# A change to a kernel

A Trainium2 kernel in raw Bass. Each change is traced through the code before it is run; then its result is given, and at the end why.

## The inputs

From the reference program:

~~~python
kernel_name = 'mk_gnn_resnorm_d4_gnn_r16_1344f4'
~~~

The reference program's inputs, by name, type and shape:

~~~text
x: float32 [3125, 128]
src: int32 [53125]
dst: int32 [53125]
edge_attr_32: float32 [53125, 32]
edge_attr_32_n2: float32 [53125, 32]
edge_type_16: int32 [53125]
edge_type_8: int32 [53125]
L0_gnn_W1: float32 [4, 128, 128]
L0_gnn_b1: float32 [4, 128]
L0_gnn_W2: float32 [4, 128, 128]
L0_gnn_b2: float32 [4, 128]
L1_gnn_W: float32 [8, 128, 128]
L1_gnn_root: float32 [128, 128]
L1_gnn_bias: float32 [128]
L2_gnn_weight: float32 [8, 128, 128]
L2_gnn_comp: float32 [16, 8]
L2_gnn_attn_w1: float32 [320, 128]
L2_gnn_attn_b1: float32 [128]
L2_gnn_attn_w2: float32 [128, 1]
L2_gnn_attn_b2: float32 [1]
L2_gnn_update: float32 [128, 128]
L3_gnn_W: float32 [8, 128, 128]
L3_gnn_bias_term: float32 [8, 128]
L3_gnn_gate_weight: float32 [8, 128, 1]
L3_gnn_gate_bias: float32 [8, 1]
L3_gnn_loop_weight: float32 [128, 128]
~~~

## The kernel

This version passes the check below. Parts that the changes do not touch are left out, as marked.

~~~python
import concourse.bass as bass
from concourse import mybir
from contextlib import ExitStack
F32 = mybir.dt.float32
BF16 = mybir.dt.bfloat16
I32 = mybir.dt.int32
I16 = mybir.dt.int16
ALU = mybir.AluOpType
ACT = mybir.ActivationFunctionType
AXX = mybir.AxisListType.X
P = 128
N = 3125
# ... lines 13 to 15 left out
BLOCKS = -(-N // P)
NP = BLOCKS * P
LASTN = N - (BLOCKS - 1) * P
TILES = -(-E // P)
STEPS = TILES + BLOCKS - 1
TQ, TC = 104, 4
LAYERS = 4
F = 16
SMALL = 13
TW = TC * P
R1, R2, R3, BASES = 8, 16, 8, 8
EPS = 1e-5
G, NB = 6, 3
SPT = G * NB
TURNS = -(-STEPS // SPT)
LASTG, LASTNB = 4, 2
WSTEPS = TURNS * SPT
GROUPS = (TURNS - 1) * NB + LASTNB
WAITS, PLACES, WROW = SPT, SPT + 6, 2 * SPT + 8
SIZES = (4, 4, 4, 5)
PARTS_AT = (0, 4, 8, 12)
TPT = sum(SIZES)
AHEAD_T = 3
RING, RW = AHEAD_T * TPT, D + 16
# ... lines 40 to 45 stand in the diff
FB = 16
NA = -(-N // (2 * FB)) * 2 * FB
FBLOCKS = NA // FB
FG, FNB = 5, 5
FIT = -(-(TILES + FBLOCKS - 1) // (FG * FNB))
FSTEPS = FIT * FG * FNB
FH = -(-FSTEPS // 2)
FW = 2 * FH
AHEAD = FG * FNB
FROW = 32
FCOLS = BLOCKS * FB
PAIRS = FBLOCKS // 2
FSLOTS = 3
TURN = 4 * FSLOTS
COUNT_MAX = 255
COUNT_MASK = 1023
PARTS3 = 3
KB = 512
CH = -(-NA // KB)
QB = 5
NI = BLOCKS // QB
SLOTS = 3
USES = [len(range(s, QB, SLOTS)) for s in range(SLOTS)]
BANKS = 5
# ... lines 70 to 75 stand in the diff
assert FULLQ == TQ - 1
TAILN = NA - (BLOCKS - 1) * P
HALF = 2 * DE
class At:
    def __init__(self, k, r):
        self.k, self.r = k, r
    def plus(self, d):
        q, r = divmod(self.r + d, 3)
        return At(self.k + q if q else self.k, r)
    def num(self, mul=1, add=0):
        return self.k * (3 * mul) + (self.r * mul + add)
    def third(self, mul, add):
        return self.k * mul + add
    def exists(self):
        return not isinstance(self.k, int) or self.num() >= 0
    def last(self):
        return isinstance(self.k, int) and self.num() == TURNS - 1
def chunk(c):
    return min(KB, NA - c * KB)
def blocks_of(c):
    return -(-chunk(c) // P)
def gnn(nc, x, src, dst, ea1, ea2, et16, et8, g0w1, g0b1, g0w2, g0b2, g1w, g1root, g1bias,
        g2w, g2comp, g2aw1, g2ab1, g2aw2, g2ab2, g2upd, g3w, g3bias, g3gw, g3gb, g3loop, out):
    with ExitStack() as ctx:
# ... lines 100 to 104 left out
        def sem(name):
            return ctx.enter_context(nc.semaphore(name))
# ... lines 107 to 111 left out
        table3 = dram("table3", (NP * R3, D))
# ... lines 113 to 116 left out
        def carve(shape, dt=F32):
# ... lines 118 to 121 left out
            assert used[0] + words <= BLOCKS * NA // 2
# ... lines 123 to 137 left out
        assert R1 * TW <= SLOTS * SW
# ... lines 139 to 152 left out
        hot = carve([P, NB, G, P])
        un = carve([P, BLOCKS, D])
        bwd = big[0:TQ, hot_at:hot_at + R1 * TW].rearrange("q (r e) -> q r e", r=R1)
        assert hot_at + R1 * TW <= used[0]
# ... lines 157 to 167 left out
        tab = carve([P, (R1 + 1) * D + R3])
        tab2 = carve([P, (R2 + 1) * D])
        rows = carve([P, 3, D])
        b3row = carve([P, R3, D])
        gwrow = carve([P, R3, D])
        gbrow = carve([P, R3])
        gcon = carve([P, R3])
# ... lines 175 to 184 left out
        glog = carve([P, R3])
        gate = carve([P, R3])
        xT1 = carve([P, 3, D])
        xo = carve([P, 3, D])
        assert used[0] <= BLOCKS * NA // 2
# ... lines 190 to 207 left out
        edge_i = carve([1, 2, WSTEPS + SPT], I32)
        edge_f = carve([1, 2, WSTEPS + SPT])
# ... lines 210 to 226 left out
        assert 3 * QB * D + TILES <= NP
# ... lines 228 to 238 left out
        assert o0 + R1 * TW // 2 + 4 <= NP + PARTS3 * NP // 2
# ... lines 240 to 246 left out
        assert o3 + FW <= NP + PARTS3 * NP // 2
# ... lines 248 to 259 left out
        walk_i = sb("walk_i", [1, TURNS, WROW], I32)
        gwalk = sb("gwalk", [1, 2, WSTEPS], I16)
        ends_i = sb("ends_i", [1, P], I32)
        peak_row = sb("peak_row", [1, P + 1])
        peak_i = sb("peak_i", [1, 1], I32)
        peak = sb("peak", [P, 2])
        ends_f = sb("ends_f", [P, 1])
        node_io = sb("node_io", [P, P])
        node_rep = sb("node_rep", [P, P * FG // 2])
        node_iof = node_rep[:, :].bitcast(BF16).rearrange("p (n j) -> p n j", j=FG)
        node_iob = sb("node_iob", [P, P], BF16)
        sl_in = node_rep[:, 0:BASES * SL].rearrange("p (b o) -> p b o", b=BASES)
        sl_out, sl_tmp = (node_rep[:, at_:at_ + R2 * SL].rearrange("p (r o) -> p r o", r=R2)
                          for at_ in (BASES * SL, (BASES + R2) * SL))
        compb = sb("compb", [P, R2, BASES])
        tile_io = sb("tile_io", [P, TC])
        part_io = sb("part_io", [P, 1])
        tmax = sb("tmax", [P, 6, TC])
        tmax_i = sb("tmax_i", [P, 3, TC], I32)
        ident = sb("ident", [P, P])
        ones = sb("ones", [P, P])
        zerob = sb("zerob", [P, KB], BF16)
        epst = sb("epst", [P, 1])
# ... lines 283 to 288 stand in the diff
        dst_in = sem("dst_in")
        ids_in = sem("ids_in")
        x_in = sem("x_in")
        tab_in = sem("tab_in")
        small_in = sem("small_in")
        iota_set = sem("iota_set")
        setup_dve = sem("setup_dve")
        sel_ready = sem("sel_ready")
        walk_ps = sem("walk_ps")
        walk_set = sem("walk_set")
        gtable_set = sem("gtable_set")
        table0_set = [sem(f"table0_set{s}") for s in range(3)]
        group_free = sem("group_free")
        gidx_set = sem("gidx_set")
        msgs_in = [[sem(f"msgs_in{u}{c}") for c in range(len(SIZES))] for u in range(AHEAD_T)]
        tiles_in = sem("tiles_in")
        tiles_ps = sem("tiles_ps")
        tiles_set = sem("tiles_set")
        near_pads = sem("near_pads")
        near_in = sem("near_in")
        counting = sem("counting")
        carry_ready = sem("carry_ready")
        carry_ps = sem("carry_ps")
        added_ready = sem("added_ready")
        added_ps = sem("added_ps")
        weights_ready = sem("weights_ready")
        weights_ps = sem("weights_ps")
        weights_set = sem("weights_set")
# ... lines 317 to 322 stand in the diff
        zeroed = sem("zeroed")
        idx0_set = sem("idx0_set")
        idx_set = sem("idx_set")
        diag_set = sem("diag_set")
        splitting = sem("splitting")
        xc_in = [sem(f"xc_in{i}") for i in range(2)]
        joining = sem("joining")
        joined = sem("joined")
        ends_ps = sem("ends_ps")
        ends_set = sem("ends_set")
        peak_ps = sem("peak_ps")
        peak_set = sem("peak_set")
        x3_ready = sem("x3_ready")
        sum_ready = sem("sum_ready")
        xpad_set = sem("xpad_set")
        w_in = sem("w_in")
        wmat_in = sem("wmat_in")
        bias_in = sem("bias_in")
        xt_ps = sem("xt_ps")
        prep_ps = sem("prep_ps")
        prep_ready = sem("prep_ready")
        bs_set = sem("bs_set")
        off_set = sem("off_set")
# ... lines 346 to 351 left out
        ghot_ready = sem("ghot_ready")
# ... lines 353 to 362 left out
        xn_set = sem("xn_set")
        xT_ps = sem("xT_ps")
        xT_set = sem("xT_set")
        prod_full = [sem(f"prod_full{j}") for j in range(5)]
        prod_free = [sem(f"prod_free{j}") for j in range(5)]
# ... lines 368 to 376 left out
        tab_set = sem("tab_set")
# ... lines 378 to 439 left out
        def blocks_seen(ph, b, more=0):
            return b.num(1, (ph - 1) * BLOCKS + more)
# ... lines 442 to 445 left out
        def tiles_from(u, c):
            return u.num(TPT, PARTS_AT[c])
# ... lines 448 to 451 left out
        def _(sp):
# ... lines 453 to 485 left out
            def layers(general):
                for l in range(LAYERS):
                    if general:
# ... lines 489 to 514 left out
            sp.dma_start(tab[:, 0:R1 * D].rearrange("p (r o) -> p r o", r=R1), g1w.rearrange("r d o -> d r o")).then_inc(tab_in, 16)
            sp.dma_start(tab[:, R1 * D:(R1 + 1) * D], g1root).then_inc(tab_in, 16)
            sp.dma_start(rows[:, 0, :], g1bias.partition_broadcast(P)).then_inc(tab_in, 16)
# ... lines 518 to 532 left out
            def edges_from(a, at_, rows_, width):
                return bass.AP(a.tensor, a.offset + at_, [[TW, rows_], [1, width]])
# ... lines 535 to 555 left out
            sp.dma_start(tab[:, 0:R3 * D].rearrange("p (r o) -> p r o", r=R3), g3w.rearrange("r d o -> d r o")).then_inc(tab_in, 16)
            sp.dma_start(tab[:, R3 * D:(R3 + 1) * D], g3loop).then_inc(tab_in, 16)
# ... lines 558 to 566 left out
            def rows_with_features(b):
                hold(sp, xn_set, blocks_seen(1, b, 1))
                sp.dma_start(table0[bass.ds(b.num(P), P), :], xo[:, b.r, :]).then_inc(table0_set[b.r], 16)
                for j in range(4):
                    hold(sp, prod_free[j], blocks_seen(1, b, 1))
                sp.dma_start(rows2[bass.ds(b.num(P), P), :], stage[:, b.r, 0:R2 * D]).then_inc(stage_out[b.r], 16)
            over_blocks(rows_with_features)
            rows3 = table3.rearrange("(n r) w -> n (r w)", n=NP)
            def gated_rows(b):
                hold(sp, rows_set, blocks_seen(1, b, 1))
                sp.dma_start(rows3[bass.ds(b.num(P), P), :], stage[:, b.r, 0:R3 * D]).then_inc(stage_out[b.r], 16)
            over_blocks(gated_rows)
            def results(b):
# ... lines 580 to 582 left out
                else:
                    sp.dma_start(out[bass.ds(b.num(P), P), :], xo[:, b.r, :]).then_inc(out_done[b.r], 16)
# ... lines 585 to 591 left out
        def _(pool):
# ... lines 593 to 604 left out
            nc.gpsimd.iota(edge_i[0:1, 0, :], pattern=[[1, TURNS + 1], [0, SPT]], base=-1, channel_multiplier=0).then_inc(off_set, 1)
            nc.gpsimd.iota(edge_i[0:1, 1, :], pattern=[[1, TURNS + 1], [0, SPT]], base=1, channel_multiplier=0).then_inc(off_set, 1)
            pool.wait_ge(off_set, 2)
            nc.gpsimd.memset(edge_i[0:1, 0, STEPS - LASTG + SPT - G:WSTEPS], BLOCKS - 1).then_inc(off_set, 1)
# ... lines 609 to 612 left out
            nc.gpsimd.tensor_tensor(off_f[:, 0, :], bs_f[0:1, 0:STEPS], edge_f[:, 0, SPT - G:SPT - G + STEPS], ALU.subtract)
# ... lines 614 to 621 left out
            def weights_slice(l, q):
# ... lines 623 to 627 left out
                for b in range(BASES):
                    of_b = sl_in[:, b, :].unsqueeze(1).to_broadcast([P, R2, SL])
                    by = compb[:, :, b].unsqueeze(2).to_broadcast([P, R2, SL])
# ... lines 631 to 637 left out
            def general_gathers(z, idx, table, weight):
                pool.wait_ge(ggroup_free, z * GROUPS + NB)
                def body(t):
                    sizes = groups_of(t)
                    for c, n in enumerate(sizes):
                        ordinal = z * GROUPS + t.num(NB, c)
                        hold(pool, ggroup_free, ordinal + 1)
                        _, tile = nc.values_load_multi_w_load_instructions(
                            walk_i[0:1, bass.ds(t.num(), 1), PLACES + c * sizes[0]:PLACES + c * sizes[0] + n].rearrange("p i w -> p (i w)"),
# ... lines 647 to 657 left out
                        hold(pool, gmsgs_in[c], z * (16 * of_c) + t.num(16 * G, 16 * n))
                        if weight is None:
                            pool.sem_inc(gweighted, 1)
                        else:
                            for j in range(n):
                                last = nc.gpsimd.tensor_tensor(ring[:, c * G + j, 0:D], ring[:, c * G + j, 0:D],
                                                               weight[:, bass.ds(tile[j], 1)].to_broadcast([P, D]), ALU.mult)
                            last.then_inc(gweighted, 1)
                turns(pool, body)
            def gathers(ph, table, between=None):
                def body(u):
                    sizes = SIZES[0:2] if u.last() else SIZES
                    for c, n in enumerate(sizes):
                        at_start = isinstance(u.k, int) and u.num() < AHEAD_T
                        pool.wait_ge(gidx_set, (ph - 1) * CHUNKS + FIRST if at_start else u.num(len(SIZES), (ph - 1) * CHUNKS + c + 1))
# ... lines 673 to 678 left out
                    if between and isinstance(u.k, int) and u.num() == 0:
# ... lines 680 to 697 left out
            def passes(general):
# ... lines 699 to 701 left out
                for ph, table, idx, weight in ((1, table1, idx8, w1), (2, table2, tile16, w2), (3, table3, idx8, None)):
# ... lines 703 to 707 left out
                    if general:
# ... lines 709 to 733 left out
        def _(pe):
# ... lines 735 to 767 left out
            def load_row(t, lo, n, top):
                _, vals = nc.values_load_multi_w_load_instructions(
                    walk_i[0:1, bass.ds(t.num(), 1), lo:lo + n].rearrange("p i w -> p (i w)"), engines=[mybir.EngineType.PE],
# ... lines 771 to 800 left out
            def general_sums(z, nodes_first, degrees):
                def body(t):
                    sizes = groups_of(t)
                    blk = load_row(t, 0, sum(sizes), (BLOCKS - 1) * P)
                    for c, n in enumerate(sizes):
                        ordinal = z * GROUPS + t.num(NB, c)
                        pe.wait_ge(gweighted, ordinal + 1)
                        pe.wait_ge(ghot_ready, ordinal + 1)
                        for j in range(n):
                            at_ = blk[c * sizes[0] + j]
                            a, b = ring[:, c * G + j, 0:D], hot[:, c, j, :]
                            last = nc.tensor.matmul(acc[:, bass.ds(at_, P)], *((b, a) if nodes_first else (a, b)),
                                                    start=False, stop=True, skip_group_check=True)
                            if degrees:
                                last = nc.tensor.matmul(misc[:, bass.ds(at_ // P, 1)], hot[:, c, j, :], ones[:, 0:1],
# ... lines 816 to 938 left out
                            late(l, 4 * c, 4 * c + 4)
                            layer_rows(l, c)
                        late(l, 16, BLOCKS - 1)
                    else:
                        late(l, 0, BLOCKS - 1)
                    block_sums(l, range(4, CH), BLOCKS - 1, False).then_inc(sum_ready, 1)
                for c in range(CH):
                    layer_rows(LAYERS - 1, c)
            def first_products():
                def body(i):
                    def tp(q):
                        pe.wait_ge(xb_ready, seen(i, q) + 1)
                        pe.wait_ge(xTb_ready, seen(i, q) + 1)
                        o = (5 + q % 2) * KB
                        nc.tensor.transpose(acc[:, o:o + P], xb[:, q, :], ident[:, :]).then_inc(tp_full, 1)
                    tp(0)
                    for q in range(QB):
                        if q + 1 < QB:
                            tp(q + 1)
                        pe.wait_ge(xTb_ready, seen(i, q) + 3)
                        for j, (c0, c1) in enumerate(PRODUCTS1):
                            b = bank_of(q, j)
                            pe.wait_ge(bank_free[b], bank_use(i, q, j) + 1)
                            nc.tensor.matmul(acc[:, b * KB:b * KB + c1 - c0], xTb[:, q, :], tab[:, c0:c1],
                                             start=True, stop=True).then_inc(bank_full[b], 1)
                pe.wait_ge(tab_set, 1)
                nodes(pe, body)
                pe.wait_ge(xTb_ready, BLOCKS + 2)
                for b in range(BANKS):
                    pe.wait_ge(bank_free[b], NI * 3 + 1)
            def clear_bank(b):
                nc.tensor.matmul(acc[:, b * KB:(b + 1) * KB], zerob[:, 0:P], zerob[:, :], start=True, stop=True)
            def transposed(ph, b):
                pe.wait_ge(xn_set, blocks_seen(ph, b, 1))
                after(pe, prod_free[SIDE], blocks_seen(ph, b))
                nc.tensor.transpose(acc[:, BANK3 * KB:BANK3 * KB + P], xo[:, b.r, :], ident[:, :]).then_inc(xT_ps, 1)
            def products(ph, b):
                if ph == 1:
                    side = (SIDE, acc[:, BANK3 * KB + P:BANK3 * KB + 2 * P], tab2[:, R2 * D:(R2 + 1) * D])
                    parts = [(j, psum_bank(4 + j), tab2[:, j * KB:(j + 1) * KB]) for j in range(4)] + [side]
                else:
                    side = (SIDE, acc[:, BANK3 * KB + P:BANK3 * KB + 2 * P + R3], tab[:, R3 * D:(R3 + 1) * D + R3])
                    parts = [side] + [(j, psum_bank(4 + j), tab[:, j * KB:(j + 1) * KB]) for j in range(2)]
                pe.wait_ge(xT_set, blocks_seen(ph, b, 1))
                for j, o, table in parts:
                    after(pe, prod_free[j], blocks_seen(ph, b))
                    nc.tensor.matmul(o, xT1[:, b.r, :], table, start=True, stop=True).then_inc(prod_full[j], 1)
            def sums(ph, t):
                sizes = groups_of(t)
                width = D + 1 if ph == 1 else D
                if ph == 3:
                    blk = load_row(t, 0, sum(sizes), 2 * KB)
                elif t.last():
                    blk = load_row(t, 0, sum(sizes), 2 * KB)
                    upto = load_row(t, WAITS, len(sizes), TILES)
                else:
                    blk = load_row(t, 0, WAITS + len(sizes), max(2 * KB, TILES))
                    upto = blk[WAITS:]
                place = load_row(t, PLACES, sum(sizes), (RING - 1) * RW)
                def landed(u, k):
                    pe.wait_ge(msgs_in[u.r][k], msgs_before(ph, u, k) + 16 * SIZES[k])
                for c, n in enumerate(sizes):
                    if ph < 3:
                        pe.wait_ge(tiles_in, (upto[c] & COUNT_MASK) + (ph - 1) * TILES)
                    elif c == 0:
                        if isinstance(t.k, int) and t.num() == 0:
# ... lines 1005 to 1012 left out
                    pe.wait_ge(hot_ready, t.num(NB, (ph - 1) * GROUPS + c + 1))
                    for j in range(n):
                        s = c * sizes[0] + j
                        last = nc.tensor.matmul(acc[:, bass.ds(blk[s], width)], hot[:, c, j, :], ring_flat[:, bass.ds(place[s], width)],
# ... lines 1017 to 1019 left out
            def one_pass(ph, general):
                def body(t):
                    b = t.plus(-1)
                    made = ph < 3 and b.exists()
                    for c in ([] if general else sums(ph, t)):
                        if c == 1 and made:
                            transposed(ph, b)
                    if general and made:
# ... lines 1028 to 1030 left out
                    if not general and b.exists() and not (isinstance(b.k, int) and b.num() + 3 >= BLOCKS):
                        pe.wait_ge(sum_read, blocks_seen(ph, b, 1))
                        clear_bank(b.r)
                if general:
# ... lines 1035 to 1059 left out
                for c in range(TC):
                    last = nc.tensor.transpose(misc[:, c * TQ:(c + 1) * TQ], total[:, 0, c * P:(c + 1) * P], ident[0:TQ, 0:TQ])
                last.then_inc(weights_ps, 1)
                pe.wait_ge(weights_set, 1)
            def pair_weights():
                pe.wait_ge(prod_free[3], BLOCKS)
                pe.wait_ge(xe_in, 32)
                for n in range(2):
                    last = nc.tensor.transpose(misc[:, n * F:(n + 1) * F], xe[:, n, :], ident[0:F, 0:F])
                last.then_inc(xeT_ps, 1)
                pe.wait_ge(xeT_ready, 1)
                nc.tensor.matmul(misc[0:F, 0:D], xeT[:, 0:F], wattn[:, 0, :], start=True, stop=False)
                nc.tensor.matmul(misc[0:F, 0:D], xeT[:, F:2 * F], wattn[:, 1, :], start=False, stop=False)
                nc.tensor.matmul(misc[0:F, 0:D], feT[:, :], wattn[0:HALF, 2, :], start=False, stop=True).then_inc(h_ps_full, 1)
                pe.wait_ge(alpha_ready, 2)
                nc.tensor.matmul(misc[:, 0:F], alphab[:, :], ident[0:F, 0:F], start=True, stop=True).then_inc(h_ps_full, 1)
            def passes(general):
                hold(pe, un_ready, made(LAYERS, 0))
                first_products()
                edge_weights()
                pe.wait_ge(tab2_in, 32)
                one_pass(1, general)
                for j in (0, 1, 2, 4):
                    pe.wait_ge(prod_free[j], BLOCKS)
                pe.wait_ge(sum_read, BLOCKS)
                pair_weights()
                pe.wait_ge(tab_set, 2)
                one_pass(2, general)
                for j in (0, 1, 4):
                    pe.wait_ge(prod_free[j], 2 * BLOCKS)
                pe.wait_ge(sum_read, 2 * BLOCKS)
                one_pass(3, general)
            with pe.If(peak_pe > 0):
                general_layers()
                passes(True)
            with pe.Else():
                dense_layers()
                passes(False)
        @block.scalar
        def _(act):
            nc.scalar.preload_act_table(ACT.Copy)
            act.wait_ge(ends_ps, 1)
            nc.scalar.activation(peak_row[:, 0:P], acc[0:1, 5 * KB + 384:5 * KB + 384 + P], ACT.Copy).then_inc(ends_set, 1)
            nc.scalar.activation(ends_i[0:1, :], acc[0:1, 6 * KB + 384:6 * KB + 384 + P], ACT.Copy).then_inc(ends_set, 1)
            act.wait_ge(tiles_ps, 1)
            for t, bank in ((tile8, 3), (tile16, 4)):
                nc.scalar.activation(t[:, :].rearrange("p (q c) -> p c q", c=TC),
                                     acc[:, bank * KB:bank * KB + TILES].rearrange("p (c q) -> p c q", c=TC),
                                     ACT.Copy).then_inc(tiles_set, 1)
            hold(act, ends_set, 2)
            def copy_out(i, r, end):
                hold(act, fstep_done, (end & COUNT_MASK) + AHEAD)
                nc.scalar.activation(adj[:, :, bass.ds(i * (TURN * 2 * FB) + r * 2 * FB, 2 * FB)].rearrange("p h (k n) -> p h k n", k=2),
                                     fslots[r % FSLOTS].rearrange("p k (h n) -> p h k n", n=FB), ACT.Copy).then_inc(flushed, 1)
                hold(act, flushed, i * TURN + (r + 1))
                nc.scalar.activation(fslots[r % FSLOTS], zerob[:, 0:FCOLS].unsqueeze(1).to_broadcast([P, 2, FCOLS]), ACT.Copy).then_inc(zeroed, 1)
# ... lines 1116 to 1131 left out
            for l in range(LAYERS):
                for half, chunks in enumerate((range(0, 4), range(4, CH))):
                    act.wait_ge(sum_ready, l * 2 + (half + 1))
# ... lines 1135 to 1167 left out
            def hand_on(ph, u, c):
                if isinstance(u.k, int) and u.num(len(SIZES), c) >= CHUNKS:
# ... lines 1170 to 1181 left out
            def after_group(ph, t, c):
                act.wait_ge(group_free, t.num(NB, (ph - 1) * GROUPS + c + 1))
# ... lines 1184 to 1186 left out
            def features(ph, b):
                act.wait_ge(xT_ps, blocks_seen(ph, b, 1))
                nc.scalar.activation(xT1[:, b.r, :], acc[:, BANK3 * KB:BANK3 * KB + P], ACT.Copy).then_inc(xT_set, 1)
            def table_parts(b):
                act.wait_ge(stage_out[b.r], slots_used(1, b))
                for j in range(2):
                    act.wait_ge(prod_full[j], blocks_seen(1, b, 1))
                    nc.scalar.activation(stage[:, b.r, j * KB:(j + 1) * KB], psum_bank(4 + j), ACT.Copy).then_inc(prod_free[j], 1)
            def gates(b):
                act.wait_ge(glog_ready, b.num(1, 1))
# ... lines 1197 to 1257 left out
        def _(dve):
# ... lines 1259 to 1272 left out
            for t, w in ((step_io, FW), (node_io, P), (tile_io, TC), (part_io, 1), (col_io, FCOLS)):
                link(nc.vector.tensor_copy(t[:, :], iota_i[:, o:o + w]))
                o += w
            nc.vector.tensor_copy(node_iob[:, :], node_io[:, :])
# ... lines 1277 to 1286 left out
            link(nc.vector.tensor_tensor(tmax[0:TQ, 4:6, :], tmax[0:TQ, 4:6, :],
                                         tmax[0:TQ, 3:4, :].to_broadcast([TQ, 2, TC]), ALU.max))
# ... lines 1289 to 1306 left out
            WHOLE = (TURNS - 1) * SPT
# ... lines 1308 to 1317 left out
            nc.vector.tensor_scalar(walk_i[0:1, :, 0:SPT], turn_f[0:1, 0, :].rearrange("p (i s) -> p i s", i=TURNS), float(KB), None, ALU.mult)
            nc.vector.tensor_scalar(walk_i[0:1, :, PLACES:PLACES + SPT], turn_f[0:1, 1, :].rearrange("p (i s) -> p i s", i=TURNS),
# ... lines 1320 to 1335 left out
            dve.wait_ge(walk_ps, 2)
            link(nc.vector.scalar_tensor_tensor(drel[:, :], bs_f[:, 0:STEPS], -float(P), acc[:, KB:KB + STEPS], ALU.mult, ALU.add))
            dve.wait_ge(walk_ps, 3)
            nc.vector.tensor_copy(fin[:, 0, :].rearrange("p (h s) -> p h s", h=2),
                                  acc[:, 5 * KB:7 * KB].rearrange("p (h s) -> p h s", h=2)[:, :, 0:FH])
            nc.vector.tensor_copy(fin[:, 1, 0:FH], acc[:, 0:FH])
            link(nc.vector.tensor_copy(fin[:, 1, FH:FW], misc[:, 0:FH]))
            nc.vector.engine_nop().then_inc(walk_set, 2)
            nc.vector.tensor_copy(fsrc_i[:, 0, :], fin[:, 1, :])
            link(nc.vector.scalar_tensor_tensor(fdrel[:, :], fbs_f[:, :], -float(FB), fin[:, 0, :], ALU.mult, ALU.add))
            nc.vector.tensor_single_scalar(fsrc_i[:, 1, :], fsrc_i[:, 0, :], 7, ALU.arith_shift_right)
            nc.vector.tensor_scalar(fcount[:, :], fdrel[:, :], 0.0, None, ALU.is_ge)
            link(nc.vector.tensor_single_scalar(fsrc_i[:, 2, :], fsrc_i[:, 0, :], P - 1, ALU.bitwise_and))
            nc.vector.tensor_copy(flow[:, :], fsrc_i[:, 2, :])
            link(nc.vector.scalar_tensor_tensor(fcount[:, :], fdrel[:, :], float(FB), fcount[:, :], ALU.is_lt, ALU.mult))
            link(nc.vector.tensor_copy(fhi[:, :], fsrc_i[:, 1, :]))
            link(nc.vector.scalar_tensor_tensor(fkey[:, :], fhi[:, :], float(FB), fdrel[:, :], ALU.mult, ALU.add))
            link(nc.vector.scalar_tensor_tensor(fkey[:, :], fkey[:, :], 1.0, fcount[:, :], ALU.add, ALU.mult))
            link(nc.vector.tensor_scalar(fkey[:, :], fkey[:, :], -1.0, None, ALU.add))
            link(nc.vector.tensor_copy(later_f[:, :], later_i[:, :]))
            link(nc.vector.tensor_tensor(later_f[:, :], later_f[:, :], ids_f[:, 0, :], ALU.is_equal))
            link(nc.vector.tensor_reduce(peak[0:TQ, 0:1], later_f[:, :], AXX, ALU.max))
            dve.wait_ge(off_set, 6)
# ... lines 1359 to 1367 stand in the diff
            with dve.Fori(0, FIT) as k:
                for q in range(FNB):
                    dve.wait_ge(fstep_done, k * AHEAD + (q + 1) * FG)
                    nc.vector.tensor_tensor(flo[:, q, :, :], node_iof[:, :, :],
                                            flow[:, bass.ds(k * (FG * FNB) + q * FG, FG)].unsqueeze(1).to_broadcast([P, P, FG]),
                                            ALU.is_equal)
                    for j in range(FG):
                        last = nc.vector.tensor_scalar(foh[:, q, j, :], col_io, fkey[:, bass.ds(k * (FG * FNB) + q * FG + j, 1)], None,
                                                       ALU.is_equal)
                    last.then_inc(foh_ready, 1)
            dve.wait_ge(ends_set, 1)
            link(nc.vector.tensor_reduce(peak[0:1, 1:2], peak_row[:, :], AXX, ALU.max))
            nc.vector.tensor_copy(peak_i[0:1, 0:1], peak[0:1, 1:2]).then_inc(peak_set, 1)
            dve.wait_ge(fstep_done, FSTEPS + AHEAD)
            dve.wait_ge(flushed, PAIRS)
            flat = adj[:, :, :].rearrange("p h n -> p (h n)")
            w = (BLOCKS - 1) * (NA + P)
            nc.vector.tensor_tensor(flat[:, 0:w].rearrange("p (b k) -> p b k", b=BLOCKS - 1)[:, :, 0:P],
                                    flat[:, 0:w].rearrange("p (b k) -> p b k", b=BLOCKS - 1)[:, :, 0:P],
                                    ident[:, :].unsqueeze(1).to_broadcast([P, BLOCKS - 1, P]), ALU.add)
            nc.vector.tensor_tensor(flat[:, w:w + TAILN], flat[:, w:w + TAILN], ident[:, 0:TAILN], ALU.add).then_inc(diag_set, 1)
            def rows_of(c):
                return P if c < CH - 1 else TAILN
            def split_chunk(l, c, u):
                nb, n_ = blocks_of(c), rows_of(c)
                p0, p1, p2 = (x3[0:n_, s, 4 * c:4 * c + nb, :] for s in range(PARTS3))
                rem = split[0:n_, 0:nb * D].rearrange("p (b f) -> p b f", f=D)
                def then(ins, n):
                    ins.then_inc(splitting, 1)
                    hold(dve, splitting, made(l, c) * 4 + n)
                then(nc.vector.tensor_copy(p0, u), 1)
                then(nc.vector.tensor_tensor(rem, u, p0, ALU.subtract), 2)
                if l < 0:
                    nc.vector.engine_nop().then_inc(un_ready, 1)
                then(nc.vector.tensor_copy(p1, rem), 3)
                then(nc.vector.tensor_tensor(p2, rem, p1, ALU.subtract), 4)
                nc.vector.engine_nop().then_inc(x3_ready, nb)
            for s in range(PARTS3):
                nc.vector.memset(x3[TAILN:P, s, BLOCKS - 1, :], 0.0)
            for c in range(CH):
                dve.wait_ge(un_ps, c + 1)
                split_chunk(-1, c, acc[0:rows_of(c), 6 * KB:6 * KB + blocks_of(c) * D].rearrange("p (b f) -> p b f", f=D))
                if c == CH - 3:
                    nc.vector.memset(unc[:, 0, 0, :], 0.0).then_inc(xpad_set, 1)
            hold(dve, peak_set, 1)
            peak_dve = load_peak(mybir.EngineType.DVE)
            def general_hots(z):
                dve.wait_ge(ggroup_free, z * GROUPS + NB)
                def body(t):
# ... lines 1417 to 1423 stand in the diff
                nc.vector.tensor_copy(w2T, misc[:, 0:D])
                dve.wait_ge(bias_in, 32)
                nc.vector.tensor_scalar(b2b, ones[:, :], b2c[:, l:l + 1], None, ALU.mult).then_inc(prep_ready, 1)
                dve.wait_ge(prep_ps, 2 * l + 2)
                nc.vector.tensor_copy(l0c[:, 0:2 * D], misc[:, D:3 * D]).then_inc(prep_ready, 1)
                dve.wait_ge(prep_ready, 2 * l + 2)
            def updates(l):
                last = l == LAYERS - 1
                if last:
                    dve.wait_ge(wmat_in, 48)
                for c in range(CH):
                    nb, n_ = blocks_of(c), rows_of(c)
                    dve.wait_ge(un_ps, made(l, c + 1))
                    if last and c == CH - 1:
                        nc.vector.memset(un[TAILN:P, BLOCKS - 1, :], 0.0)
                    o = un[0:n_, 4 * c:4 * c + nb, :] if last else unc[0:n_, 0, 0:nb, :]
                    own = last_bank(c) if last else misc
                    nc.vector.tensor_tensor(o, own[0:n_, 0:nb * D].rearrange("p (b f) -> p b f", f=D),
                                            wrow[0:n_, :].unsqueeze(1).to_broadcast([n_, nb, D]), ALU.add).then_inc(un_ready, 1)
                    if not last:
                        hold(dve, un_ready, made(l, c + 1))
                        split_chunk(l, c, o)
            def join_parts(l):
# ... lines 1447 to 1453 left out
            def layers(general):
                for l in range(LAYERS):
                    if l < LAYERS - 1:
                        merge(l)
                    if general:
# ... lines 1459 to 1464 left out
            def norm(i, stage_):
# ... lines 1466 to 1481 left out
                else:
                    after(dve, xn_ready, seen(i) if not (isinstance(i, int) and i == 0) else 0)
                    after(dve, tp_full, seen(i) if not (isinstance(i, int) and i == 0) else 0)
                    hold(dve, chain, i * CPI + 3)
                    for q in range(QB):
                        nc.vector.tensor_scalar(xb[:, q, :], yb[:, q, :], bag[:, q, 0:1], rstd[:, q:q + 1],
                                                ALU.subtract, ALU.mult).then_inc(xb_ready, 1)
                    hold(dve, xb_ready, seen(i) + QB)
                    nc.vector.engine_nop().then_inc(chain, 1)
            def first_nodes():
                def body(i, ahead):
                    for q in range(QB):
                        if ahead:
                            norm(i + 1, q)
                        s = q % SLOTS
                        bk = [acc[:, bank_of(q, j) * KB:(bank_of(q, j) + 1) * KB] for j in range(3)]
                        def full(j):
                            dve.wait_ge(bank_full[bank_of(q, j)], bank_use(i, q, j) + 1)
                        def freed(ins, j):
                            ins.then_inc(bank_free[bank_of(q, j)], 1)
                        b1 = bass.ds(i * QB + q, 1)
                        after(dve, stage_out[s], slot_use(i, q) * 16)
                        full(1)
                        freed(nc.vector.tensor_copy(stage[:, s, KB:2 * KB], bk[1]), 1)
                        full(2)
                        freed(nc.vector.tensor_tensor(rest[:, b1, :].rearrange("p b f -> p (b f)"), bk[2][:, 0:D], rows[:, 0, :], ALU.add), 2)
                for n_ in range(NORMS):
                    norm(0, n_)
                nodes_ahead(dve, body)
            def hot_group(ph, t, c):
                sizes = groups_of(t)
                before = t.plus(-1)
                if before.exists():
# ... lines 1515 to 1521 stand in the diff
                link_at = b.num(CPB, CPI * NI + (ph - 1) * BLOCKS * CPB)
                dve.wait_ge(chain, link_at)
                after(dve, xn_set, blocks_seen(ph, b))
                if general:
                    own = flat(un)
                else:
                    c = 1 if t is None else 0
                    at_ = At(BLOCKS // 3, 0) if t is None else t
                    dve.wait_ge(group_free, at_.num(NB, (ph - 1) * GROUPS + c + 1))
                    own = acc[:, b.r * KB:b.r * KB + D]
                    if ph == 1:
                        nc.vector.tensor_copy(indeg[:, bass.ds(b.num(), 1)], acc[:, b.r * KB + D:b.r * KB + D + 1])
                nc.vector.tensor_tensor(y1[:, :], own, flat(rest), ALU.add).then_inc(sum_read, 1)
                hold(dve, sum_read, blocks_seen(ph, b, 1))
                nc.vector.scalar_tensor_tensor(y1[:, :], y1[:, :], 0.0, flat(xn), ALU.max, ALU.add).then_inc(chain, 1)
                hold(dve, chain, link_at + 1)
                nc.vector.bn_stats(bst1[:, :], y1[:, :]).then_inc(chain, 1)
                hold(dve, chain, link_at + 2)
                nc.vector.bn_aggr(bag1[:, :], bst1[:, :]).then_inc(bag1_ready, 1)
            def block_norm(ph, b):
                link_at = b.num(CPB, CPI * NI + (ph - 1) * BLOCKS * CPB)
                dve.wait_ge(std1_ready, blocks_seen(ph, b, 1))
# ... lines 1544 to 1550 left out
                nc.vector.tensor_scalar(xn[:, bass.ds(b.num(), 1), :].rearrange("p b f -> p (b f)"), y1[:, :], bag1[:, 0:1], rstd1[:, 0:1],
                                        ALU.subtract, ALU.mult).then_inc(chain, 1)
            def table_parts(ph, b):
                own = rest[:, bass.ds(b.num(), 1), :].rearrange("p b f -> p (b f)")
                if ph == 1:
                    dve.wait_ge(stage_out[b.r], slots_used(1, b))
                    for j in (2, 3):
                        dve.wait_ge(prod_full[j], blocks_seen(1, b, 1))
                        nc.vector.tensor_copy(stage[:, b.r, j * KB:(j + 1) * KB], psum_bank(4 + j)).then_inc(prod_free[j], 1)
                    dve.wait_ge(prod_full[SIDE], blocks_seen(1, b, 1))
                    nc.vector.tensor_scalar(own, acc[:, BANK3 * KB + P:BANK3 * KB + 2 * P], indeg[:, bass.ds(b.num(), 1)], None,
                                            ALU.mult).then_inc(prod_free[SIDE], 1)
                else:
                    dve.wait_ge(prod_full[SIDE], blocks_seen(2, b, 1))
                    nc.vector.tensor_tensor(glog[:, :], acc[:, BANK3 * KB + 2 * P:BANK3 * KB + 2 * P + R3], gcon[:, :], ALU.add
                                            ).then_inc(glog_ready, 1)
                    nc.vector.tensor_copy(own, acc[:, BANK3 * KB + P:BANK3 * KB + 2 * P]).then_inc(prod_free[SIDE], 1)
                    dve.wait_ge(stage_out[b.r], slots_used(2, b))
                    for j in range(2):
                        dve.wait_ge(prod_full[j], blocks_seen(2, b, 1))
                        nc.vector.tensor_tensor(stage[:, b.r, j * KB:(j + 1) * KB], psum_bank(4 + j),
                                                b3row[:, :, :].rearrange("p r o -> p (r o)")[:, j * KB:(j + 1) * KB], ALU.add
                                                ).then_inc(prod_free[j], 1)
                    dve.wait_ge(gate_ready, b.num(1, 1))
                    for j in range(2):
                        hold(dve, prod_free[j], blocks_seen(2, b, 1))
                        half = stage[:, b.r, j * KB:(j + 1) * KB].rearrange("p (r w) -> p r w", w=D)
                        last = nc.vector.tensor_tensor(half, half, gate[:, j * R3 // 2:(j + 1) * R3 // 2].unsqueeze(2).to_broadcast([P, R3 // 2, D]),
                                                       ALU.mult)
                    last.then_inc(rows_set, 1)
            def one_pass(ph, general):
                def body(t):
                    b, before = t.plus(-1), t.plus(-2)
                    if not general:
# ... lines 1585 to 1588 left out
                    if b.exists():
                        block_sum(ph, t, b, general)
                    if not general and not t.last():
# ... lines 1592 to 1594 left out
                if general:
# ... lines 1596 to 1608 left out
                block_sum(ph, None, last, general)
# ... lines 1610 to 1618 left out
            def edge_weights():
# ... lines 1620 to 1637 left out
                for z in range(2):
                    nc.vector.tensor_tensor(carry[:, 2 * z * R1:(2 * z + 1) * R1], edge_k[:, 1 - z:2 - z].to_broadcast([TQ, R1]),
                                            edge_k[:, 2:3].to_broadcast([TQ, R1]), ALU.mult)
# ... lines 1641 to 1670 left out
            def gate_constants():
                dve.wait_ge(tab_in, 5 * 16)
                gtmp = un[:, 0:R3, :]
                counted(nc.vector.tensor_tensor(gtmp, tab[:, 0:R3 * D].rearrange("p (r o) -> p r o", r=R3), gwrow[:, :, :], ALU.mult))
                counted(nc.vector.tensor_reduce(tab[:, (R3 + 1) * D:(R3 + 1) * D + R3], gtmp, AXX, ALU.add))
# ... lines 1676 to 1678 left out
                nc.vector.engine_nop().then_inc(tab_set, 1)
            def pair_weights():
                counted(nc.vector.tensor_single_scalar(w1[:, :].bitcast(I32), tile16[:, :], R2 - 1, ALU.bitwise_and))
                counted(nc.vector.tensor_copy(rel16[:, :], w1[:, :].bitcast(I32)))
                dve.wait_ge(h_ps_full, 1)
                counted(nc.vector.tensor_tensor(hsum[:, :], misc[0:F, 0:D], rows[0:F, 1, :], ALU.add))
                nc.vector.scalar_tensor_tensor(hdot[:, :], hsum[:, :], 0.0, rows[0:F, 2, :], ALU.max, ALU.mult,
                                               accum_out=logit[:, :]).then_inc(logit_ready, 1)
                dve.wait_ge(alpha_ready, 1)
                nc.vector.tensor_scalar(alphab[:, :], ones[0:F, :], alpha[:, :], None, ALU.mult).then_inc(alpha_ready, 1)
                dve.wait_ge(h_ps_full, 2)
                counted(nc.vector.tensor_copy(alphar[:, :], misc[:, 0:F]))
                for r in range(R2):
                    if r == 0:
                        counted(nc.vector.tensor_scalar(w2[:, :], rel16[:, :], float(r), alphar[:, r:r + 1], ALU.is_equal, ALU.mult))
                    else:
                        counted(nc.vector.tensor_scalar(w1[:, :], rel16[:, :], float(r), alphar[:, r:r + 1], ALU.is_equal, ALU.mult))
                        counted(nc.vector.tensor_tensor(w2[:, :], w2[:, :], w1[:, :], ALU.add))
                nc.vector.engine_nop().then_inc(weights_set, 1)
            def passes(general):
                dve.wait_ge(un_ready, made(LAYERS, 0))
                nc.vector.tensor_copy(idx8[:, :], tile8[:, :]).then_inc(idx_set, 1)
                nc.vector.memset(ring[:, :, D:D + 1], 1.0)
                nc.vector.memset(near_i[:, :], -1)
                nc.vector.memset(kinds_i[:, :], 0).then_inc(near_pads, 1)
                dve.wait_ge(x_in, 32)
                dve.wait_ge(tab_in, 48)
                nc.vector.engine_nop().then_inc(tab_set, 1)
                first_nodes()
# ... lines 1708 to 1713 stand in the diff
                one_pass(2, general)
                one_pass(3, general)
            with dve.If(peak_dve > 0):
                nc.vector.tensor_copy(idx0[:, :], tile8[:, :]).then_inc(counting, 1)
                dve.wait_ge(counting, 1)
                nc.vector.tensor_single_scalar(idx0[:, :], idx0[:, :], 3, ALU.arith_shift_right).then_inc(idx0_set, 1)
                nc.vector.tensor_scalar(walk_i[0:1, :, 0:SPT], gwalk[0:1, 0, :].rearrange("p (i s) -> p i s", i=TURNS), float(P), None, ALU.mult)
                nc.vector.tensor_copy(walk_i[0:1, :, PLACES:PLACES + SPT], gwalk[0:1, 1, :].rearrange("p (i s) -> p i s", i=TURNS)
                                      ).then_inc(walk_general, 1)
                layers(True)
                n_count[0] = 1
                passes(True)
            with dve.Else():
                layers(False)
                n_count[0] = 0
                passes(False)
_INS = ['x', 'src', 'dst', 'edge_attr_32', 'edge_attr_32_n2', 'edge_type_16', 'edge_type_8',
        'L0_gnn_W1', 'L0_gnn_b1', 'L0_gnn_W2', 'L0_gnn_b2', 'L1_gnn_W', 'L1_gnn_root', 'L1_gnn_bias',
        'L2_gnn_weight', 'L2_gnn_comp', 'L2_gnn_attn_w1', 'L2_gnn_attn_b1', 'L2_gnn_attn_w2', 'L2_gnn_attn_b2',
        'L2_gnn_update', 'L3_gnn_W', 'L3_gnn_bias_term', 'L3_gnn_gate_weight', 'L3_gnn_gate_bias', 'L3_gnn_loop_weight']
_OUTS = [((N, D), 'float32')]
def kernel(**inputs):
    import numpy as _np
# ... lines 1737 to 1751 left out
~~~

## The check

Each version is built for the chip and then run in the instruction-level simulator with its race detector on. The run must end, and the outputs must be finite and agree with the reference within bounds. A version can fail by a data race, a semaphore race, a deadlock, NaN or inf, wrong values, a read of memory that it has not written, or a refusal by the build. The simulator fills memory that was never written with NaN and refuses most reads of bytes that still belong to an earlier tile.

## Change 1, to the kernel above

~~~diff
--- before.py
+++ after.py
@@ -40,6 +40,7 @@
 CHUNKS = (TURNS - 1) * len(SIZES) + 2
 FIRST = AHEAD_T * len(SIZES)
 BANK3 = 3
+NODES_AT = 384
 SL = 8
 SLICES = D // SL
 SLOPS = 2 * BASES - 1
@@ -70,6 +71,7 @@
 assert max(FSTEPS, TILES, PAIRS) <= COUNT_MASK
 assert TQ * TC == TILES and NI * QB == BLOCKS and TURNS == BLOCKS and (BLOCKS - 1) * P < NA <= NP
 assert (TURNS - 1) * SPT + LASTG * LASTNB == STEPS and (TURNS - 1) * TPT + SIZES[0] + SIZES[1] == TILES
+assert 2 * P + R3 <= NODES_AT <= KB - P
 assert 2 * KB + D + 1 <= BANK3 * KB and TURNS % AHEAD_T == 1
 FULLQ, ENDQ = E // TW, E % TW
 EVENQ = FULLQ // 16 * 16
@@ -283,6 +285,7 @@
         indeg = sb("indeg", [P, BLOCKS])
         acc = ps("acc", [P, 7 * KB])
         misc = ps("misc", [P, KB])
+        node_ps = acc[:, BANK3 * KB + NODES_AT:BANK3 * KB + NODES_AT + P]
         fslots = [acc[:, i * 2 * KB:(i + 1) * 2 * KB].rearrange("p (k c) -> p k c", k=2)[:, :, 0:FCOLS]
                   for i in range(FSLOTS)]
         pads_set = sem("pads_set")
@@ -317,6 +320,7 @@
         indeg_clear = sem("indeg_clear")
         ends_ready = sem("ends_ready")
         hot_ready = sem("hot_ready")
+        nodes_set = sem("nodes_set")
         foh_ready = sem("foh_ready")
         fstep_done = sem("fstep_done")
         flushed = sem("flushed")
@@ -1359,9 +1363,9 @@
             dve.wait_ge(gwalk_set, 1)
             nc.vector.tensor_reduce(peak_row[0:1, P:P + 1], off_f[:, 0, :], AXX, ALU.max)
             nc.vector.engine_nop().then_inc(ends_ready, 1)
-            def one_hot(o, s, n):
+            def one_hot(o, numbers, s, n):
                 return nc.vector.tensor_tensor(
-                    o, node_iob[:, :].unsqueeze(1).to_broadcast([P, n, P]),
+                    o, numbers.unsqueeze(1).to_broadcast([P, n, P]),
                     drel[:, bass.ds(s, n)].unsqueeze(2).to_broadcast([P, n, P]), ALU.is_equal)
             link(nc.vector.tensor_copy(node_iof[:, :, :], node_io[:, :].unsqueeze(2).to_broadcast([P, P, FG])))
             dve.wait_ge(tiles_set, 2)
@@ -1417,7 +1421,7 @@
                     sizes = groups_of(t)
                     for c, n in enumerate(sizes):
                         dve.wait_ge(ggroup_free, z * GROUPS + t.num(NB, c + 1))
-                        one_hot(hot[:, c, 0:n, :], t.num(SPT, c * sizes[0]), n).then_inc(ghot_ready, 1)
+                        one_hot(hot[:, c, 0:n, :], node_iob[:, :], t.num(SPT, c * sizes[0]), n).then_inc(ghot_ready, 1)
                 turns(dve, body)
             def merge(l):
                 dve.wait_ge(prep_ps, 2 * l + 1)
@@ -1515,7 +1519,7 @@
                     dve.wait_ge(group_free, before.num(NB, (ph - 1) * GROUPS + c + 1))
                 else:
                     after(dve, group_free, (ph - 1) * GROUPS)
-                one_hot(hot[:, c, 0:sizes[c], :], t.num(SPT, c * sizes[0]), sizes[c]).then_inc(hot_ready, 1)
+                one_hot(hot[:, c, 0:sizes[c], :], node_ps, t.num(SPT, c * sizes[0]), sizes[c]).then_inc(hot_ready, 1)
             def block_sum(ph, t, b, general):
                 def flat(a):
                     return a[:, bass.ds(b.num(), 1), :].rearrange("p b f -> p (b f)")
@@ -1708,6 +1712,9 @@
                 dve.wait_ge(small_in, SMALL * 16)
                 dve.wait_ge(xn_ready, BLOCKS)
                 edge_weights()
+                if not general:
+                    nc.vector.tensor_copy(node_ps, node_io[:, :]).then_inc(nodes_set, 1)
+                    dve.wait_ge(nodes_set, 1)
                 one_pass(1, general)
                 gate_constants()
                 pair_weights()
~~~

### Trace

1. The hunks in order.
- `NODES_AT = 384` is a new constant.
- A new assert reads `2 * P + R3 <= NODES_AT <= KB - P`.
- `node_ps` names columns 384 to 511 of `acc` bank 3.
- `nodes_set` is a new semaphore.
- `one_hot` takes its node numbers as an argument.
- `general_hots` passes `node_iob[:, :]`, the SBUF bf16 row.
- `hot_group` passes `node_ps`, so each dense hot group reads PSUM bank 3.
- Dense `passes` gains a copy of `node_io` into `node_ps`, with an increment and a wait, between `edge_weights()` and `one_pass(1, general)`.

2. Range and shape. With P = 128 and R3 = 8, the assert is 264 <= 384 <= 384, which holds. Bank 3 starts at column 1536, so `node_ps` covers columns 1920 to 2047, the last 512 bytes of the bank. The broadcast operand is `[P, n, P]` with a zero step on the middle dimension, as before. The shapes agree.

3. Operand legality. VectorE may read PSUM, and may write it in a 4-byte type. `node_io` is declared by `sb("node_io", [P, P])`; `acc` by `ps("acc", [P, 7 * KB])` with 512 elements per bank, hence fp32. The one-hot compare has `node_ps` from PSUM and `drel` from SBUF: one PSUM tensor input, within the limit of one. No 2-port mode existed for this two-tensor instruction. Values 0 to 127 are exact in fp32 and in bf16, so equality is unchanged.

4. First write before first read. The DVE copies, `.then_inc(nodes_set, 1)`, then `dve.wait_ge(nodes_set, 1)`. One increment, one waiter, dense path only. The general path hands in `node_iob` and never reads `node_ps` through `one_hot`. Could a dense hot group precede the copy? `hot_group` takes a phase number `ph`, and the printed use belongs to `one_pass`, which follows the wait. `node_io` itself was written at setup by `nc.vector.tensor_copy(t[:, :], iota_i[...])`. No uninitialised read shows.

5. Do the stored numbers survive? During the passes PE writes bank 3 in `transposed`, columns 0 to 127, and in the side product: columns 128 to 255 in phase 1, 128 to 263 in phase 2. Neither names columns 384 to 511. A start=True matmul clears the written bits of the whole 2 KiB bank but leaves the data, as the Trainium skill's PSUM page states. `clear_bank(b.r)` touches banks 0 to 2 only. `sums` writes at `blk[s]`, bounded by `2 * KB`, width at most 129, so below bank 3. The product banks are 4 upward. The numbers stay correct by value.

6. Could the initial copy meet an earlier bank 3 user? `first_products` uses banks 0 to 4 and waits at its end for `bank_free` of all five. Those frees come from engines that have read the banks. Edge weights use `misc` in the printed part; lines 1035 to 1059 are left out, so nothing is concluded about other banks there. The first `transposed(1, 0)` waits `xn_set >= 1`, which follows a block norm issued on the DVE after the copy. The copy is ordered before that transpose.

7. Bytes are disjoint, but is the bank? The skill's PSUM page states that different engines accessing one bank and quadrant at once collide even at disjoint columns. All these accesses cover 128 partitions, so every quadrant is shared. How does the base code keep bank 3 exclusive? `transposed` has `after(pe, prod_free[SIDE], blocks_seen(ph, b))`: the transpose writes columns 0 to 127 only, while SIDE guards columns 128 upward, so this wait serves the bank rather than the bytes. `products` waits `xT_set`, placed on ACT's read of the transpose. The DVE's old reads of bank 3 lie between `prod_full[SIDE]` and `prod_free[SIDE]`. The old chain is PE, ACT, PE, DVE, strictly serial.

8. Does the new reader join that chain? `hot_group` waits `group_free` for the same group of the preceding turn: `before.num(NB, (ph - 1) * GROUPS + c + 1)`. In phase 1 at t = 5, c = 0 that is 4*3 + 1 = 13. It neither waits for `prod_full[SIDE]` or `xT_set`, nor does `transposed` wait for `hot_ready` of a later group.

9. Trace of phase 1, turn 4. PE's `one_pass` calls `transposed(1, b)` with b = 3 when `c == 1`, after `xn_set >= 4`. On the DVE, `block_sum` and the norm for block 3 happen in turn 4. `body` also names `before = t.plus(-2)`. Group 13 was already freed by turn 4's c = 0 matmuls, before PE's c = 1 point. So by its wait on `group_free >= 13` alone, the DVE's turn 5 hot group 0 could start while PE runs transpose 3, ACT reads it in `features`, or PE writes the side product.

10. Could DVE program order close this? If the DVE always finished `table_parts` for block 3, which waits `prod_full[SIDE]`, before its next hot group, PE's bank 3 work would be finished. Lines 1585 to 1588 and 1592 to 1594, where these calls stand, are left out. The name `before = t - 2` is printed and no other printed line of `body` uses it; it fits work on a block deferred by a turn, which puts hot groups between the norm and `table_parts`. That placement is not proved by the printed text.

11. Phase 3 and the edges. In phase 3 `made` is false, so no transpose or side product runs and `node_ps` is read alone. At t = 0, `b.exists()` is false, so no conflict. The last turn has only `LASTNB` = 2 groups. The exposure is phases 1 and 2, in the middle turns.

12. Weighing. Legality, range, values, initialisation and the semaphore hold. No added wait can block, since its increment stands one line above it. The remaining fault is bank 3: DVE reads of `node_ps` against PE writes and ACT reads there, with only `group_free` on the reader, which does not cover those writes. The forecast is a PSUM bank conflict, reported as a data race. Doubt remains from the left-out order in `body`.

Verdict before the run: it fails with a data race (chance of passing: 30 in 100).

### Result

The version failed with a data race.

~~~text
PsumBankConflict: PSUM bank conflict (core 0): PE WRITE(acc) and the earlier DVE READ(acc) both use PSUM bank 3, partitions 0-31, and nothing orders them: the earlier instruction is DVE instruction #1262 and engine PE is only synchronized with DVE instructions through #1260.
Prior Instruction I-45431 : DVE TensorTensor wait:S[group_free]>=5 out=[dt.float32@adj_set+21748:[[39200, 128], [1, 768]]] in=[dt.float32@acc_set+1920:[[3584, 128], [0, 6], [1, 128]], dt.bfloat16@drel_set+42:[[440, 128], [1, 6], [0, 128]]] op=AluOpType.is_equal  update:S[hot_ready]++1
Current Instruction I-30458 :  PE Matmult wait:S[xn_set]>=1 out=[dt.float32@acc_set+1536:[[3584, 128], [1, 128]]] in=[dt.float32@ident_set:[[128, 128], [1, 128]], dt.float32@adj_set+37312:[[39200, 128], [1, 128]]] start_tensor_calc=True stop_tensor_calc=True is_transpose=True tile_size=(128, 128) tile_position=(0, 0)  update:S[xT_ps]++1
~~~

## Trying a fix

Steps 7 to 9 found it: DVE #1262 (`group_free` 5, `drel` 42: turn 2, group 1) reads bank 3; PE's block 0 transpose is synchronized through #1260. Phase 1 fills all eight banks; bank 6 is idle afterwards. Phase 1 needs SBUF, later phases bank 6.

~~~diff
--- before.py
+++ after.py
@@ -286,5 +286,5 @@
         acc = ps("acc", [P, 7 * KB])
         misc = ps("misc", [P, KB])
-        node_ps = acc[:, BANK3 * KB + NODES_AT:BANK3 * KB + NODES_AT + P]
+        node_ps = acc[:, 6 * KB + NODES_AT:6 * KB + NODES_AT + P]
         fslots = [acc[:, i * 2 * KB:(i + 1) * 2 * KB].rearrange("p (k c) -> p k c", k=2)[:, :, 0:FCOLS]
                   for i in range(FSLOTS)]
@@ -1520,5 +1520,6 @@
                 else:
                     after(dve, group_free, (ph - 1) * GROUPS)
-                one_hot(hot[:, c, 0:sizes[c], :], node_ps, t.num(SPT, c * sizes[0]), sizes[c]).then_inc(hot_ready, 1)
+                numbers = node_iob[:, :] if ph == 1 else node_ps
+                one_hot(hot[:, c, 0:sizes[c], :], numbers, t.num(SPT, c * sizes[0]), sizes[c]).then_inc(hot_ready, 1)
             def block_sum(ph, t, b, general):
                 def flat(a):
@@ -1713,10 +1714,10 @@
                 dve.wait_ge(xn_ready, BLOCKS)
                 edge_weights()
+                one_pass(1, general)
+                gate_constants()
+                pair_weights()
                 if not general:
                     nc.vector.tensor_copy(node_ps, node_io[:, :]).then_inc(nodes_set, 1)
                     dve.wait_ge(nodes_set, 1)
-                one_pass(1, general)
-                gate_constants()
-                pair_weights()
                 one_pass(2, general)
                 one_pass(3, general)
~~~

PE waits for `prod_free[2]` at `BLOCKS` before the `h_ps_full` increments that the DVE awaits in `pair_weights`, so the copy follows every phase 1 use of bank 6. Phase 2 products use banks 3 to 5; phase 3 has none. The risks are a left-out later use of bank 6 and a phase 2 hot group issued before the copy. Both look unlikely, so passing is favoured. Chance of passing: 86 in 100.

The patched version passed the check.

The pass confirms the order: no conflict was reported with phase 1 on `node_iob` and later phases on bank 6; the patched version was not run on a chip. The patch cures the fault and gives up the PSUM read in phase 1. The cause's "Phase 1 fills all eight banks; bank 6 is idle afterwards" rests partly on left-out lines, such as the definition of `psum_bank`. The assert on `NODES_AT` still speaks of bank 3's columns.

## Why change 1 failed

By the Trainium skill's PSUM page, two engines may not access one bank and quadrant at the same time, even at disjoint columns, so their accesses need an order. The `group_free` increment that the reported read waits for frees the hot slot and does not cover PE's later transpose in bank 3. Before the change the dense hot groups read `node_iob` in SBUF, outside that rule.

By that page a chip raises `PSUM_COLLISION` and can return wrong data when the accesses overlap; a chip would be exposed to this too.

The trace in hindsight. The forecast was right. Steps 7 to 9 decided it; the message shows step 9's pattern in an earlier turn, with hot group 1 in place of group 0. Step 6 is false in "`first_products` uses banks 0 to 4": its transposes go to `(5 + q % 2) * KB`, so banks 5 and 6 too, though bank 3 stays covered. The `xn_set` increment that step 6 relies on stands on a left-out line, and step 10's deferred `table_parts` was a guess. Step 4 is false where it speaks of a printed use of `hot_group`: only its definition is printed, and its calls are left out. The result settles step 10's doubt this far: DVE order does not hold this later hot read behind the transpose. Phase 2, named in step 11, was not reached in the failing run; in the patched version its hot groups read bank 6, away from the transpose and side product in bank 3.

To carry over. When an operand of a VectorE or ScalarE instruction moves from SBUF into spare columns of a PSUM bank, check every other engine's access to that whole bank and quadrant for an order against the new reads, not just the columns.
